# A change to a kernel

A Trainium2 kernel in raw Bass. Each change is traced through the code before it is run; then its result is given, and at the end why.

## The inputs

From the reference program:

~~~python
kernel_name = 'mk_audio_tower_d1_tok_audfeat512_r4_8d91f5'
~~~

The reference program's inputs, by name, type and shape:

~~~text
x: float32 [64, 196, 96]
L0_tok_kv_w: float32 [1152, 96]
L0_tok_kv_g: float32 [1152]
L0_tok_kv_b: float32 [1152]
L0_tok_kv_m: float32 [1152]
L0_tok_kv_v: float32 [1152]
L0_tok_q_w: float32 [384, 96]
L0_tok_q_g: float32 [384]
L0_tok_q_b: float32 [384]
L0_tok_q_m: float32 [384]
L0_tok_q_v: float32 [384]
L0_tok_proj_w: float32 [128, 768]
L0_tok_proj_g: float32 [128]
L0_tok_proj_b: float32 [128]
L0_tok_proj_m: float32 [128]
L0_tok_proj_v: float32 [128]
L0_tok_attention_biases: float32 [12, 196]
L0_tok_bias_idxs: int32 [49, 196]
L0_attn_W_Q: float32 [128, 128]
L0_attn_W_K: float32 [128, 128]
L0_attn_W_V: float32 [128, 128]
L0_attn_W_G: float32 [128, 128]
L0_attn_W_O: float32 [128, 128]
L0_attn_gn_weight: float32 [128]
L0_attn_gn_bias: float32 [128]
L0_ffn_gate_w: float32 [128, 16]
L0_ffn_w1: float32 [16, 128, 512]
L0_ffn_b1: float32 [16, 512]
L0_ffn_w2: float32 [16, 512, 128]
L0_ffn_b2: float32 [16, 128]
L0_ffn_sw1: float32 [128, 512]
L0_ffn_sb1: float32 [512]
L0_ffn_sw2: float32 [512, 128]
L0_ffn_sb2: float32 [128]
~~~

## The kernel

This version passes the check below. Parts that the changes do not touch are left out, as marked.

~~~python
import math
from contextlib import ExitStack
import numpy as np
import concourse.bass as bass
from concourse import mybir
F32 = mybir.dt.float32
BF16 = mybir.dt.bfloat16
I32 = mybir.dt.int32
ALU = mybir.AluOpType
ACT = mybir.ActivationFunctionType
AX = mybir.AxisListType
ds = bass.ds
B, RES, STRIDE = 64, 14, 2
N = RES * RES
# ... lines 15 to 25 left out
T2 = 2 * NQ
# ... lines 27 to 30 left out
TG = 4
NG = NP // TG
GT = TG * T2
E = 16
HID = 512
HC = HID // 128
CAP = T // E
TH = CAP // 2
EC = 8
ROW = D + E
SA, SB_ = -(-CAP // 16), 16
SLOTS = SA * SB_
RING = 4
EG = 8
def chunk_rows(c):
    return min(CR, ROWS - c * CR)
def build(nc, d, out):
    with ExitStack() as ctx:
        tok_scope = ExitStack()
        scope = [ctx]
        def sb(name, shape, dt=F32):
            return scope[0].enter_context(nc.sbuf_tensor(name, shape, dt))
        def sem(name):
            return ctx.enter_context(nc.semaphore(name))
        bank = [ctx.enter_context(nc.psum_tensor(f"bank{k}", [128, 512], F32)) for k in range(8)]
        s_bank, t_bank, m_bank = bank[0:3], bank[3:5], bank[5:8]
        prob_rows = nc.dram_tensor("prob_rows", [T, ROW], F32).ap()
        list_d = nc.dram_tensor("list_scratch", [E, SLOTS], F32).ap()
        bias_d = nc.dram_tensor("bias_scratch", [3, H, NQ * N], F32).ap()
        ident = sb("ident", [128, 128])
        w_q, w_k, w_o = (sb(n, [D, D]) for n in ("w_q", "w_k", "w_o"))
        w_vg = sb("w_vg", [D, 2 * D])
        head_mask = sb("head_mask", [D, RH])
        decay = sb("decay", [T2, RH, T2])
        gn_w, gn_b = sb("gn_w", [T2, D]), sb("gn_b", [T2, D])
        gate_w = sb("gate_w", [D, E])
        sw1, sw2 = sb("sw1", [D, HID]), sb("sw2", [128, HC, D])
        sb1, sb2 = sb("sb1", [128, HC]), sb("sb2", [T2, D])
        same_expert = sb("same_expert", [128, 128])
        before = sb("before", [128, 128])
        iota_slot = sb("iota_slot", [T2, SB_])
# ... lines 72 to 77 stand in the diff
        bias_cols = sb("bias_cols", [HALF, 2, H])
        q_w = sb("q_w", [KD, H, C])
        k_w = sb("k_w", [KD, H, C])
        par_qk = sb("par_qk", [KD, 4, 2 * H])
        s_qk = sb("s_qk", [KD, 2, 2 * H])
        q_aug = sb("q_aug", [KD, H, CA])
        k_aug = sb("k_aug", [KD, H, CA])
        qk_mat = sb("qk_mat", [CA, H, CA])
        par_v = sb("par_v", [128, 4, DH + D])
        s_v = sb("s_v", [128, 2, DH + D])
        v_w = sb("v_w", [C, DH])
        v_aug = sb("v_aug", [CA, H, VD + 1])
        proj = sb("proj", [128, DH // 128, D])
        idx_f = sb("idx_f", [HALF, 2, 7 * N], I32)
        onehot = [sb(f"onehot{p}", [HALF, 2, 7 * N], BF16) for p in range(2)]
        bias_rest = sb("bias_rest", [HALF, 2, H])
        bias_parts = sb("bias_parts", [HALF, 2, 3, 32], BF16)
        bias_out = sb("bias_out", [96, 2, 7 * N])
        bias_neg = sb("bias_neg", [CR, CH, N])
        bias_low = sb("bias_low", [CR, 2, CH, N])
        x_t = [sb(f"x_t{p}", [CA, 2 * N]) for p in range(2)]
        x_n = [sb(f"x_n{p}", [HALF, 4, CA]) for p in range(2)]
        g_t = sb("g_t", [CA, 2, ROWS])
        probs = sb("probs", [CR, 2, CH, N])
        neg_max = sb("neg_max", [CR, 2, CH])
        p_t = sb("p_t", [HALF, 2, ROWS])
        px_t = sb("px_t", [CA, H, T2])
        o_rec = sb("o_rec", [T2, 2, H // 2])
        o_sb = sb("o_sb", [T2, DH])
        o_u = sb("o_u", [T2, DH])
        o_a = sb("o_a", [T2, DH])
        three = sb("three", [T2, 1])
# ... lines 110 to 121 left out
        stats2 = sb("stats2", [T2, TG, 6])
        mean_var2 = sb("mean_var2", [T2, TG, 2])
        mean_all, rstd_all = sb("mean_all", [T2, NP]), sb("rstd_all", [T2, NP])
        hn = [sb(f"hn{p}", [T2, TG, D]) for p in range(2)]
        ret_scope = ExitStack()
        scope[0] = ret_scope
        ln_t = sb("ln_t", [D, GT])
        k_t = sb("k_t", [D, GT])
        v_sb = sb("v_sb", [T2, TG, D])
        gate_all = sb("gate_all", [T2, NP, D])
        q_heads = [sb(f"q_heads{p}", [D, RH, T2]) for p in range(2)]
        sc_tmp = sb("sc_tmp", [T2, RH // 2, T2])
        sc = [sb(f"sc{p}", [T2, RH, T2]) for p in range(2)]
        ret = sb("ret", [T2, TG * RH, RD])
        ret_c = sb("ret_c", [T2, TG * RH, RD])
        ret_sq = sb("ret_sq", [T2, TG * RH, RD])
        ret_n = sb("ret_n", [T2, TG, D])
        gmean = sb("gmean", [T2, TG * RH])
        gstd = sb("gstd", [T2, TG * RH])
        z = [sb(f"z{p}", [T2, TG, D]) for p in range(2)]
        z_t = [sb(f"z_t{p}", [D, GT]) for p in range(2)]
        ret_scope.close()
        scope[0] = ctx
        prob_j = sb("prob_j", [T2, TG, E * EC])
        xp = sb("xp", [128, GT])
        thr = sb("thr", [128, 1], I32)
        digit = sb("digit", [128, 2, 3], I32)
        cand, mask, flip = (sb(n, [128, 3], I32) for n in ("cand", "mask", "flip"))
        cnt = sb("cnt", [128, 3])
        above, equal, scan_e, sel, scan_s = (sb(n, [128, GT]) for n in ("above", "equal", "scan_e", "sel", "scan_s"))
        col = sb("col", [128, 4])
        hid = [sb(f"hid{p}", [128, HC, GT]) for p in range(2)]
# ... lines 154 to 159 stand in the diff
        hot_b = sb("hot_b", [T2, TG, EC, E, SB_], BF16)
        list_t = sb("list_t", [EG * SA, 2, EG, SB_])
        list_s = sb("list_s", [EG * SA, 2, SB_])
        list_r = sb("list_r", [2 * E, TH])
        idx_all = sb("idx_all", [TH, 2 * E], I32)
        idx2 = [sb(f"idx2{p}", [TH, 2], I32) for p in range(RING)]
        tok = [[sb(f"tok{p}{s}", [TH, ROW]) for s in range(2)] for p in range(RING)]
        tok_t = [sb(f"tok_t{p}", [D, CAP]) for p in range(2)]
        w1 = [sb(f"w1{p}", [D, HID]) for p in range(RING)]
        w2 = [sb(f"w2{p}", [128, HC, D]) for p in range(RING)]
        b1 = [sb(f"b1{p}", [128, HC]) for p in range(RING)]
        b2 = [sb(f"b2{p}", [TH, D]) for p in range(RING)]
        ehid = [sb(f"ehid{p}", [128, HC, CAP]) for p in range(2)]
        y = [[sb(f"y{p}{s}", [TH, D]) for s in range(2)] for p in range(RING)]
        small_in, wts2_in = sem("small_in"), sem("wts2_in")
        names = ("step ln_step gn_step stat_step var_ready std_ready ln_ready lt_ready lt_copied q_ready k_ready k_copied vg_ready vg_copied qm_made "
# ... lines 176 to 189 stand in the diff
        tok_in = [sem(f"tok_in{p}") for p in range(RING)]
        ew_in = [sem(f"ew_in{p}") for p in range(RING)]
        out_rows = out.rearrange("(i p) c -> p i c", p=T2)
        const_in = sem("const_in")
        wts_in = sem("wts_in")
        idx_in = [sem(f"idx_in{p}") for p in range(2)]
        bias_back = sem("bias_back")
        bias_stored = [sem(f"bias_stored{p}") for p in range(2)]
        ones_set = sem("ones_set")
        x_in = [sem(f"x_in{p}") for p in range(2)]
        set_dve = sem("set_dve")
        set_act = sem("set_act")
        bank_read, parts_done = sem("bank_read"), sem("parts_done")
        mat_ready = sem("mat_ready")
        mat_copied = sem("mat_copied")
        hot_made = sem("hot_made")
        bias_mm = sem("bias_mm")
        bias_copied = sem("bias_copied")
        g_ready, g_copied = sem("g_ready"), sem("g_copied")
        s_ready, s_taken = sem("s_ready"), sem("s_taken")
        ttr_done, exp_done = sem("ttr_done"), sem("exp_done")
        t_ready, pt_copied = sem("t_ready"), sem("pt_copied")
        px_ready, px_copied = sem("px_ready"), sem("px_copied")
        o_ready, o_read, o_rec_done = sem("o_ready"), sem("o_read"), sem("o_rec_done")
        u_ready, a_ready = sem("u_ready"), sem("a_ready")
        at_ready, at_copied = sem("at_ready"), sem("at_copied")
        h_ready, h_copied = sem("h_ready"), sem("h_copied")
        dve_waited, pool_waited = sem("dve_waited"), sem("pool_waited")
        idx_flat = d["idx"].rearrange("q k -> (q k)")
        W7 = 7 * N
        def row_of_h(g):
            return h_all[:, g, :]
        with nc.Block() as block:
            @block.sync
            def _(sp):
# ... lines 225 to 251 left out
                for part, o in ((0, bias_neg[:]), (1, bias_low[:, 0]), (2, bias_low[:, 1])):
                    flat = bias_d[part].rearrange("h (q k) -> (h q) k", k=N)
                    sp.dma_start(o[:, 0:CH - 1, :], flat[0:(CH - 1) * CR].rearrange("(c p) k -> p c k", p=CR)).then_inc(bias_back, 16)
                    sp.dma_start(o[0:chunk_rows(CH - 1), CH - 1, :], flat[(CH - 1) * CR:ROWS]).then_inc(bias_back, 16)
                for o, n in ((w_q, "w_q"), (w_k, "w_k"), (w_vg, "w_vg"), (w_o, "w_o"), (head_mask, "head_mask"), (decay, "decay"),
                             (gate_w, "gate_w"), (sw1, "sw1"), (sw2, "sw2"), (sb1, "sb1"), (same_expert, "same_expert"),
                             (before, "before"), (iota_slot, "iota_slot"), (tok_col, "tok_col"), (tile_num, "tile_num"), (diag, "diag")):
# ... lines 259 to 280 left out
                sp.wait_ge(list_done, 1)
                sp.dma_start(list_d.rearrange("(g e) (a b) -> (e a) g b", g=2, a=SA), list_s[:]).then_inc(list_out, 16)
# ... lines 283 to 291 left out
            def _(pool):
# ... lines 293 to 297 left out
                    nc.gpsimd.memset(x_n[p][:, :, C:CA], 1.0).then_inc(ones_set, 1)
                pool.wait_ge(h_copied, NP)
                pool.wait_ge(wts2_in, WTS2)
                def decay_b(g, u, first=False):
                    k = TG * g + u
                    pool.wait_ge(sb_copied, k + 1)
                    if not (first and u < 2):
                        pool.wait_ge(pv_ready, k - 1)
                    nc.gpsimd.tensor_tensor(sc[u % 2][:, RH // 2:RH, :], sc_tmp[:], decay[:, RH // 2:RH, :], ALU.mult).then_inc(sb_done, 1)
                def squares(g):
                    pool.wait_ge(c_ready, g + 1)
                    nc.gpsimd.tensor_tensor(ret_sq[:], ret_c[:], ret_c[:], ALU.mult).then_inc(sq_ready, 1)
                def gate_input(g):
                    pool.wait_ge(gn_ready, g + 1)
                    nc.gpsimd.tensor_tensor(ret_n[:], ret_n[:], gn_w[:].unsqueeze(1).to_broadcast([T2, TG, D]), ALU.mult).then_inc(pool_step, 1)
                    pool.wait_ge(pool_step, 2 * g + 1)
                    nc.gpsimd.tensor_tensor(ret_n[:], ret_n[:], gn_b[:].unsqueeze(1).to_broadcast([T2, TG, D]), ALU.add).then_inc(pool_step, 1)
                    pool.wait_ge(pool_step, 2 * g + 2)
                    zg = gate_all[:, ds(TG * g, TG), :]
                    nc.gpsimd.tensor_tensor(zg, ret_n[:], zg, ALU.add).then_inc(z_done, 1)
                for u in range(TG):
                    decay_b(0, u, first=True)
                with pool.Fori(1, NG) as g:
                    decay_b(g, 0)
                    decay_b(g, 1)
                    squares(g - 1)
                    decay_b(g, 2)
                    decay_b(g, 3)
                    gate_input(g - 1)
                squares(NG - 1)
                gate_input(NG - 1)
                with pool.Fori(0, NG // 2) as j:
# ... lines 330 to 335 stand in the diff
                pool.wait_ge(sb2_added, 1)
                with pool.Fori(0, NG // 2) as j:
                    for p in range(2):
                        add_residual(2 * j + p, p)
                def gather(e, p):
                    nc.gpsimd.tensor_copy(idx2[p][:, 0:1], idx_all[:, ds(e, 1)])
                    nc.gpsimd.tensor_copy(idx2[p][:, 1:2], idx_all[:, ds(e + E, 1)]).then_inc(idx_copied, 1)
                    pool.wait_ge(idx_copied, e + 1)
                    pool.sem_inc(pool_waited, 1)
                    for s in range(2):
                        nc.gpsimd.indirect_dma_start(out=tok[p][s][:], out_offset=None, in_=prob_rows,
                                                     in_offset=bass.IndirectOffsetOnAxis(ap=idx2[p][:, s:s + 1], axis=0)).then_inc(tok_in[p], 16)
                pool.wait_ge(table_out, 16)
                pool.wait_ge(lr_done, 1)
                for e in range(RING - 1):
                    gather(e, e)
                for p in range(2):
                    pool.wait_ge(out_sent[p], 16 * NG // 2)
                def before_scattered(e):
                    if not (isinstance(e, int) and e == 0):
                        pool.wait_ge(scattered, 32 * e)
                def scatter(e, p):
                    pool.wait_ge(y_done, 2 * e + 2)
                    pool.sem_inc(pool_waited, 1)
                    for s in range(2):
                        nc.gpsimd.indirect_dma_start(out=out, out_offset=bass.IndirectOffsetOnAxis(ap=idx2[p][:, s:s + 1], axis=0),
                                                     in_=y[p][s][:], in_offset=None, compute_op=ALU.add).then_inc(scattered, 16)
                def step_expert(e, p):
                    before_scattered(e)
                    gather(e + RING - 1, (p - 1) % RING)
                    scatter(e, p)
                for e in range(RING):
# ... lines 368 to 376 left out
            def _(act):
                for k in range(7):
                    if k >= 2:
                        act.wait_ge(bias_stored[k % 2], 48 * (k // 2))
                    for n in range(4):
                        act.wait_ge(bias_mm, 4 * k + n + 1)
                        last = nc.scalar.mul(bias_out[:, k % 2, n * 343:(n + 1) * 343], s_bank[n % 2][0:96, 0:343], -1.0)
# ... lines 384 to 503 left out
                    if not first:
                        act.wait_ge(lg_ready, g - 1)
                    nc.scalar.copy(hn_g[p][:], bank[2 * p][:, 0:GT]).then_inc(hng_copied, 1)
                    nc.scalar.copy(hn_t[:, ds(GT * g, GT)], bank[2 * p][:, 0:GT]).then_inc(hnt_copied, 1)
                def take_logits(g, p):
                    act.wait_ge(lg_ready, g + 1)
                    nc.scalar.copy(logit[:, ds(TG * g, TG), :], bank[1 + 2 * p][0:T2, 0:TG * E].rearrange("p (u e) -> p u e", u=TG)).then_inc(lg_done, 1)
                copy_hnt(0, 0, True)
                copy_hnt(1, 1, True)
                take_logits(0, 0)
                with act.Fori(1, NG // 2) as j:
                    for p in range(2):
                        copy_hnt(2 * j + p, p)
                        take_logits(2 * j + p - 1, 1 - p)
                take_logits(NG - 1, 1)
                act.wait_ge(lx_ready, 1)
                nc.scalar.activation(logit[:], logit[:], ACT.Exp).then_inc(le_ready, 1)
                def gelu_shared(g, p, first=False):
                    for c in range(HC):
                        act.wait_ge(sh_ready, HC * g + c + 1)
                        if c == 0 and not first:
                            act.wait_ge(shy_ready, g - 1)
                        nc.scalar.activation(hid[p][:, c, :], bank[c][:, 0:GT], ACT.Gelu_apprx_tanh, bias=sb1[:, c:c + 1]).then_inc(sh_gelu, 1)
                def take_shared(g, p, first=False):
                    act.wait_ge(shy_ready, g + 1)
                    if not first:
                        act.wait_ge(out_sent[p], 16 * ((g - p) // 2) if isinstance(g, int) else 8 * (g - p))
                    nc.scalar.copy(out_g[p][:], bank[5 + 2 * p][0:T2, :].rearrange("p (u c) -> p u c", u=TG)).then_inc(shy_taken, 1)
                for g in range(2):
                    gelu_shared(g, g, True)
                    take_shared(g, g, True)
                with act.Fori(1, NG // 2) as j:
# ... lines 536 to 541 stand in the diff
                def gelu_expert(e, p):
                    for c in range(HC):
                        act.wait_ge(eh_ready, 2 * e + c // 2 + 1)
                        nc.scalar.activation(ehid[p % 2][:, c, :], bank[1 + c // 2][:, (c % 2) * CAP:(c % 2 + 1) * CAP], ACT.Gelu_apprx_tanh,
                                             bias=b1[p][:, c:c + 1]).then_inc(eh_gelu, 1)
                copy_tt(0, 0)
                with act.Fori(0, E // RING - 1) as j:
                    for p in range(RING):
                        gelu_expert(RING * j + p, p)
                        copy_tt(RING * j + p + 1, 1 - p % 2)
                for p in range(RING - 1):
                    gelu_expert(E - RING + p, p)
                    copy_tt(E - RING + p + 1, 1 - p % 2)
                gelu_expert(E - 1, RING - 1)
            @block.vector
            def _(dve):
                done = [0]
                def setup(ins):
                    done[0] += 1
                    ins.then_inc(set_dve, 1)
                    return done[0]
                def hot(k):
                    dve.wait_ge(idx_in[k % 2], 16 * (k // 2 + 1))
                    if k >= 2:
                        dve.wait_ge(bias_mm, 4 * (k - 1))
                    nc.vector.tensor_scalar(onehot[k % 2][:, 0, :], idx_f[:, k % 2, :], iota_off[:, 0:1], None, ALU.is_equal)
                    nc.vector.tensor_scalar(onehot[k % 2][:, 1, :], idx_f[:, k % 2, :], iota_off[:, 1:2], None, ALU.is_equal).then_inc(hot_made, 1)
                dve.wait_ge(const_in, 32)
                nc.vector.memset(bias_parts[:], 0.0).then_inc(parts_done, 1)
                dve.wait_ge(parts_done, 1)
                nc.vector.tensor_copy(bias_parts[:, :, 0, 0:H], bias_cols[:]).then_inc(parts_done, 1)
                dve.wait_ge(parts_done, 2)
# ... lines 574 to 580 left out
                for k in range(3):
                    hot(k)
# ... lines 583 to 585 left out
                for n, (s, par) in enumerate(((s_qk, par_qk), (s_v, par_v))):
                    dve.wait_ge(set_act, n + 1)
                    dve.wait_ge(set_dve, setup(nc.vector.reciprocal(s[:, 0, :], s[:, 0, :])))
                    dve.wait_ge(set_dve, setup(nc.vector.tensor_tensor(s[:, 0, :], s[:, 0, :], par[:, 0, :], ALU.mult)))
                    dve.wait_ge(set_dve, setup(nc.vector.tensor_tensor(s[:, 1, :], s[:, 0, :], par[:, 2, :], ALU.mult)))
                    dve.wait_ge(set_dve, setup(nc.vector.tensor_tensor(s[:, 1, :], par[:, 1, :], s[:, 1, :], ALU.subtract)))
                    hot(3 + n)
                for o, w, n in ((q_aug, q_w, 0), (k_aug, k_w, H)):
                    setup(nc.vector.tensor_tensor(o[:, :, 0:C], w[:], s_qk[:, 0, n:n + H].unsqueeze(2).to_broadcast([KD, H, C]), ALU.mult))
                    setup(nc.vector.tensor_copy(o[:, :, C], s_qk[:, 1, n:n + H]))
                dve.wait_ge(set_dve, done[0])
                setup(nc.vector.tensor_scalar(q_aug[:], q_aug[:], -(KD ** -0.5), None, ALU.mult))
                hot(5)
                setup(nc.vector.tensor_tensor(v_aug[0:C, :, 0:VD], v_w[:].rearrange("c (h e) -> c h e", h=H),
                                              s_v[0:C, 0, 0:DH].rearrange("c (h e) -> c h e", h=H), ALU.mult))
# ... lines 601 to 603 left out
                setup(nc.vector.tensor_tensor(proj[:], proj[:], s_v[:, 0, DH:DH + D].unsqueeze(1).to_broadcast([128, DH // 128, D]), ALU.mult))
                dve.wait_ge(set_dve, done[0])
                setup(nc.vector.tensor_scalar(proj[:], proj[:], 1.0 / 6.0, None, ALU.mult))
                setup(nc.vector.memset(three[:], 3.0))
                assert done[0] == SETUP_STEPS
                hot(6)
# ... lines 610 to 612 left out
                def add_bias(k, kp, first=False, chunks=range(CH)):
                    if not first and 0 in chunks:
                        dve.wait_ge(t_ready, 3 * k - 3)
                    for c in chunks:
# ... lines 617 to 620 left out
                        ins = nc.vector.tensor_tensor_reduce(
                            out=probs[0:m, kp, c, :], in0=s_bank[c // 2][0:m, (c % 2) * N:(c % 2 + 1) * N],
                            in1=bias_neg[0:m, c, :], scale=1.0, scalar=3.0e38, op0=ALU.add, op1=ALU.min,
# ... lines 624 to 636 left out
                def take_o(i, first=False):
                    for a in range(2):
# ... lines 639 to 644 left out
                        nc.vector.tensor_tensor(o_sb[:, a * 6 * VD:(a + 1) * 6 * VD].rearrange("p (h e) -> p h e", h=6),
                                                o[:, :, 0:VD], o_rec[:, a, :].unsqueeze(2).to_broadcast([T2, 6, VD]), ALU.mult).then_inc(o_read, 1)
                def take_h(i):
                    dve.wait_ge(h_ready, i + 1)
                    nc.vector.tensor_tensor(row_of_h(i), m_bank[2][0:T2, 0:D], s_v[0:T2, 1, DH:DH + D], ALU.add).then_inc(h_copied, 1)
                def hard_swish(i, first=False):
# ... lines 651 to 653 left out
                    nc.vector.scalar_tensor_tensor(out=o_a[:], in0=o_u[:], scalar=6.0, in1=o_sb[:], op0=ALU.min, op1=ALU.mult).then_inc(a_ready, 1)
# ... lines 655 to 679 left out
                for part in range(2):
                    nc.vector.tensor_tensor(bias_neg[:, 0:CH - 1], bias_neg[:, 0:CH - 1], bias_low[:, part, 0:CH - 1], ALU.add).then_inc(parts_done, 1)
                    m = chunk_rows(CH - 1)
                    nc.vector.tensor_tensor(bias_neg[0:m, CH - 1], bias_neg[0:m, CH - 1], bias_low[0:m, part, CH - 1], ALU.add).then_inc(parts_done, 1)
# ... lines 684 to 704 left out
                def normalise(g, first=False):
# ... lines 706 to 710 left out
                    for u in range(TG):
                        ins = nc.vector.tensor_scalar(ln[:, u, :], h_all[:, ds(TG * g + u, 1), :].rearrange("p a c -> p (a c)"),
                                                      mean_var[:, u, 0:1], rstd[:, u:u + 1], ALU.subtract, ALU.mult)
                    ins.then_inc(ln_ready, 1)
                def group_norm_a(g):
                    dve.wait_ge(ret_copied, g + 1)
                    nc.vector.tensor_reduce(gmean[:], ret[:], AX.X, ALU.add).then_inc(gn_step, 1)
                    dve.wait_ge(gn_step, GN1 * g + 1)
                    nc.vector.tensor_scalar(gmean[:], gmean[:], 1.0 / RD, None, ALU.mult).then_inc(gn_step, 1)
                    dve.wait_ge(gn_step, GN1 * g + 2)
                    nc.vector.tensor_tensor(ret_c[:], ret[:], gmean[:].unsqueeze(2).to_broadcast([T2, TG * RH, RD]), ALU.subtract).then_inc(c_ready, 1)
                def group_norm_b(g):
                    dve.wait_ge(sq_ready, g + 1)
                    nc.vector.tensor_reduce(gstd[:], ret_sq[:], AX.X, ALU.add).then_inc(gn_step, 1)
                    dve.wait_ge(gn_step, GN1 * g + 3)
                    nc.vector.tensor_scalar(gstd[:], gstd[:], 1.0 / RD, EPS, ALU.mult, ALU.add).then_inc(gvar_ready, 1)
                def group_norm_c(g, first=False):
# ... lines 728 to 732 left out
                    nc.vector.tensor_tensor(ret_n[:].rearrange("p u (h r) -> p (u h) r", h=RH), ret_c[:],
                                            gstd[:].unsqueeze(2).to_broadcast([T2, TG * RH, RD]), ALU.mult).then_inc(gn_ready, 1)
                def spread_q(g, u, first=False):
# ... lines 736 to 740 left out
                    nc.vector.tensor_tensor(q_heads[u % 2][:], bank[1][:, u * T2:(u + 1) * T2].unsqueeze(1).to_broadcast([D, RH, T2]),
                                            head_mask[:].unsqueeze(2).to_broadcast([D, RH, T2]), ALU.mult).then_inc(qm_made, 1)
                def decay_a(g, u, first=False):
# ... lines 744 to 747 left out
                    nc.vector.tensor_tensor(sc[u % 2][:, 0:RH // 2, :], bank[5][0:T2, 0:GT].rearrange("p (h t) -> p h t", h=TG),
                                            decay[:, 0:RH // 2, :], ALU.mult).then_inc(sa_done, 1)
# ... lines 750 to 781 left out
                def residual(g, p):
                    dve.wait_ge(wo_ready, g + 1)
                    hg = h_all[:, ds(TG * g, TG), :]
                    nc.vector.tensor_tensor(hg, bank[1 + 2 * p][0:T2, :].rearrange("p (u c) -> p u c", u=TG), hg, ALU.add).then_inc(h2_done, 1)
# ... lines 786 to 810 left out
                def second_norm(g, p, first=False):
# ... lines 812 to 814 left out
                    for u in range(TG):
                        ins = nc.vector.tensor_scalar(hn[p][:, u, :], h_all[:, ds(TG * g + u, 1), :].rearrange("p a c -> p (a c)"),
                                                      mean_all[:, ds(TG * g + u, 1)], rstd_all[:, ds(TG * g + u, 1)], ALU.subtract, ALU.mult)
# ... lines 818 to 825 left out
                def then(ins):
                    m[0] += 1
                    ins.then_inc(step, 1)
                    dve.wait_ge(step, m[0])
                dve.wait_ge(lg_done, NG)
                then(nc.vector.tensor_reduce(lmax[:], logit[:], AX.X, ALU.max))
                nc.vector.tensor_tensor(logit[:], logit[:], lmax[:].unsqueeze(2).to_broadcast([T2, NP, E]), ALU.subtract).then_inc(lx_ready, 1)
                dve.wait_ge(le_ready, 1)
                then(nc.vector.tensor_reduce(lsum[:], logit[:], AX.X, ALU.add))
                then(nc.vector.reciprocal(lsum[:], lsum[:]))
                dve.wait_ge(rows_copied, NG)
                nc.vector.tensor_tensor(rows[:, :, D:ROW], logit[:], lsum[:].unsqueeze(2).to_broadcast([T2, NP, E]), ALU.mult).then_inc(pr_ready, 1)
# ... lines 838 to 845 left out
                then(nc.vector.tensor_copy(xp[:], bank[4][:, 0:GT]))
                nc.vector.tensor_tensor(h_all[:], h_all[:], sb2[:].unsqueeze(1).to_broadcast([T2, NP, D]), ALU.add).then_inc(sb2_added, 1)
                n_steps = m[0]
                SEARCH = 7
                def search(q, base):
                    nc.vector.tensor_tensor(cand[:], thr[:].to_broadcast([128, 3]), digit[:, 0, :], ALU.bitwise_or).then_inc(step, 1)
                    dve.wait_ge(step, base + 1)
                    for k, hits in enumerate((above, equal, sel)):
                        ins = nc.vector.tensor_scalar(hits[:], xp[:], cand[:, k:k + 1].bitcast(F32), None, ALU.is_ge, ALU.add, accum_out=cnt[:, k:k + 1])
                    ins.then_inc(cnt_ready, 1)
                    dve.wait_ge(tot_ready, q + 1)
                    nc.vector.tensor_scalar(mask[:], bank[6][:, 0:3], CAP - 0.5, -1.0, ALU.is_ge, ALU.mult).then_inc(step, 1)
                    dve.wait_ge(step, base + 2)
                    nc.vector.tensor_tensor(flip[:], mask[:], digit[:, 1, :], ALU.bitwise_and).then_inc(step, 1)
                    dve.wait_ge(step, base + 3)
                    nc.vector.tensor_tensor(thr[:], thr[:], flip[:, 0:1], ALU.bitwise_xor).then_inc(step, 1)
                    nc.vector.tensor_tensor(flip[:, 1:2], flip[:, 1:2], flip[:, 2:3], ALU.bitwise_xor).then_inc(step, 1)
                    nc.vector.tensor_scalar(digit[:], digit[:], 2, None, ALU.logical_shift_right).then_inc(step, 1)
                    dve.wait_ge(step, base + 5)
                    nc.vector.tensor_tensor(thr[:], thr[:], flip[:, 1:2], ALU.bitwise_xor).then_inc(step, 1)
                    dve.wait_ge(step, base + 7)
                for q in range(2):
                    search(q, n_steps + SEARCH * q)
                with dve.Fori(1, NG) as g:
                    for q in range(2):
                        search(2 * g + q, n_steps + SEARCH * (2 * g + q))
                m[0] += 2 * SEARCH * NG
                t_f = thr[:].bitcast(F32)
                nc.vector.tensor_scalar(above[:], xp[:], t_f, None, ALU.is_gt, ALU.add, accum_out=col[:, 0:1])
                then(nc.vector.tensor_scalar(equal[:], xp[:], t_f, None, ALU.is_equal))
                then(nc.vector.tensor_tensor_scan(scan_e[:], equal[:], equal[:], 0.0, ALU.add, ALU.bypass))
                nc.vector.tensor_copy(col[:, 1:2], scan_e[:, GT - 1:GT]).then_inc(col_ready, 1)
                dve.wait_ge(off_ready, 1)
                then(nc.vector.tensor_scalar(col[:, 2:3], bank[6][:, 8:9], -1.0, float(CAP), ALU.mult, ALU.add))
                then(nc.vector.tensor_tensor(col[:, 2:3], col[:, 2:3], bank[6][:, 16:17], ALU.subtract))
                then(nc.vector.scalar_tensor_tensor(out=sel[:], in0=scan_e[:], scalar=col[:, 2:3], in1=equal[:], op0=ALU.is_le, op1=ALU.mult))
                then(nc.vector.tensor_tensor(sel[:], sel[:], above[:], ALU.add))
                then(nc.vector.tensor_tensor_scan(scan_s[:], sel[:], sel[:], 0.0, ALU.add, ALU.bypass))
                nc.vector.tensor_copy(col[:, 3:4], scan_s[:, GT - 1:GT]).then_inc(col_ready, 1)
                dve.wait_ge(off_ready, 2)
                then(nc.vector.tensor_scalar(col[:, 2:3], bank[6][:, 24:25], -256.0, None, ALU.add))
# ... lines 887 to 910 stand in the diff
                nc.vector.tensor_copy(idx_all[:], bank[6][0:TH, 0:2 * E]).then_inc(lr_done, 1)
                def take_y(e, p, first=False):
                    dve.wait_ge(ey_ready, e + 1)
                    dve.wait_ge(ew_in[p], 64 * (e // RING + 1) if isinstance(e, int) else 16 * (e - p) + 64)
                    if not first:
                        dve.wait_ge(scattered, 32 * (e - RING + 1))
                    for s in range(2):
                        nc.vector.tensor_tensor(y[p][s][:], bank[3][0:TH, s * D:(s + 1) * D], b2[p][:], ALU.add).then_inc(ey_taken, 1)
                    for s in range(2):
                        dve.wait_ge(ey_taken, 2 * e + s + 1)
                        nc.vector.tensor_scalar(y[p][s][:], y[p][s][:], tok[p][s][:, ds(D + e, 1)], None, ALU.mult).then_inc(y_done, 1)
                for e in range(RING):
                    take_y(e, e, first=True)
                with dve.Fori(1, E // RING) as j:
                    for p in range(RING):
                        take_y(RING * j + p, p)
            @block.tensor
            def _(pe):
                pe.wait_ge(parts_done, 6)
                for k in range(7):
                    pe.wait_ge(hot_made, k + 1)
                    for n in range(4):
                        if 4 * k + n >= 2:
                            pe.wait_ge(bank_read, 4 * k + n - 1)
                        for s in range(2):
                            ins = nc.tensor.matmul(s_bank[n % 2][0:96, 0:343], bias_parts[:, s].rearrange("p a b -> p (a b)"),
                                                   onehot[k % 2][:, s, n * 343:(n + 1) * 343], start=(s == 0), stop=(s == 1))
                        ins.then_inc(bias_mm, 1)
                pe.wait_ge(set_dve, SETUP_STEPS)
                for h in range(H):
                    ins = nc.tensor.matmul(m_bank[h // 4][0:CA, (h % 4) * CA:(h % 4 + 1) * CA], q_aug[:, h, :], k_aug[:, h, :], start=True, stop=True)
                    if h % 4 == 3:
# ... lines 943 to 1081 left out
                def scores(g, u, first=False):
# ... lines 1083 to 1086 left out
                    for a, (taken, ready) in enumerate(((sa_done, sa_ready), (sb_copied, sb_ready))):
                        if not (first and u == 0):
                            pe.wait_ge(taken, k)
                        nc.tensor.matmul(bank[5 + a][0:T2, 0:GT], k_t[:, u * T2:(u + 1) * T2], q_heads[u % 2][:, 4 * a:4 * a + 4, :],
                                         start=True, stop=True).then_inc(ready, 1)
# ... lines 1092 to 1182 left out
                ins.then_inc(xp_ready, 1)
                def shared(g, p, first=False):
                    def total(q):
                        pe.wait_ge(cnt_ready, 2 * g + q + 1)
                        nc.tensor.matmul(bank[6][:, 0:3], same_expert[:], cnt[:], start=True, stop=True).then_inc(tot_ready, 1)
                    for c in range(HC):
                        if not first:
                            pe.wait_ge(sh_gelu, HC * (g - 1) + c + 1)
                        nc.tensor.matmul(bank[c][:, 0:GT], sw1[:, c * 128:(c + 1) * 128], hn_t[:, ds(GT * g, GT)], start=True, stop=True).then_inc(sh_ready, 1)
                    total(0)
                    pe.wait_ge(sh_gelu, HC * g + HC)
                    if not first:
                        pe.wait_ge(shy_taken, g)
                    for u in range(TG):
                        for c in range(HC):
                            ins = nc.tensor.matmul(bank[5 + 2 * p][0:T2, u * D:(u + 1) * D], hid[p][:, c, u * T2:(u + 1) * T2], sw2[:, c, :],
                                                   start=(c == 0), stop=(c == HC - 1))
                    ins.then_inc(shy_ready, 1)
                    total(1)
                pe.wait_ge(xp_ready, 1)
                shared(0, 0, first=True)
                shared(1, 1)
                with pe.Fori(1, NG // 2) as j:
                    for p in range(2):
                        shared(2 * j + p, p)
                pe.wait_ge(col_ready, 1)
                nc.tensor.matmul(bank[6][:, 8:9], same_expert[:], col[:, 0:1], start=True, stop=True)
                nc.tensor.matmul(bank[6][:, 16:17], before[:], col[:, 1:2], start=True, stop=True).then_inc(off_ready, 1)
                pe.wait_ge(col_ready, 2)
                nc.tensor.matmul(bank[6][:, 24:25], before[:], col[:, 3:4], start=True, stop=True).then_inc(off_ready, 1)
                pe.wait_ge(slot_ready, 1)
# ... lines 1214 to 1226 stand in the diff
                ins.then_inc(list_ready, 1)
                pe.wait_ge(list_in, 32)
                nc.tensor.transpose(bank[6][0:TH, 0:2 * E], list_r[:], ident[0:2 * E, 0:2 * E]).then_inc(lr_ready, 1)
                def turn_tok(e, p):
                    pe.wait_ge(tok_in[p], 32 * (e // RING + 1) if isinstance(e, int) else (32 // RING) * (e - p) + 32)
                    for s in range(2):
                        ins = nc.tensor.transpose(bank[0][:, s * TH:(s + 1) * TH], tok[p][s][:, 0:D], ident[0:TH, 0:TH])
                    ins.then_inc(tt_ready, 1)
                def hidden(e, p, first=False):
                    pe.wait_ge(ew_in[p], 64 * (e // RING + 1) if isinstance(e, int) else 16 * (e - p) + 64)
                    pe.wait_ge(tt_copied, e + 1)
                    for c in range(HC):
                        if not first and c % 2 == 0:
                            pe.wait_ge(eh_gelu, HC * (e - 1) + c + 2)
                        ins = nc.tensor.matmul(bank[1 + c // 2][:, (c % 2) * CAP:(c % 2 + 1) * CAP], w1[p][:, c * 128:(c + 1) * 128], tok_t[p % 2][:],
                                               start=True, stop=True)
                        if c % 2:
                            ins.then_inc(eh_ready, 1)
                def output(e, p, first=False):
                    pe.wait_ge(eh_gelu, HC * e + HC)
                    if not first:
                        pe.wait_ge(ey_taken, 2 * e)
                    for s in range(2):
                        for c in range(HC):
                            ins = nc.tensor.matmul(bank[3][0:TH, s * D:(s + 1) * D], ehid[p % 2][:, c, s * TH:(s + 1) * TH], w2[p][:, c, :],
                                                   start=(c == 0), stop=(c == HC - 1))
                    ins.then_inc(ey_ready, 1)
                turn_tok(0, 0)
                hidden(0, 0, first=True)
                turn_tok(1, 1)
                hidden(1, 1)
# ... lines 1258 to 1275 left out
def constants():
# ... lines 1277 to 1283 left out
    same = r[:, None] // EC == r[None, :] // EC
    return {
# ... lines 1286 to 1289 left out
        "iota_slot": np.tile(np.arange(SB_, dtype=f), (T2, 1)),
        "tok_col": np.arange(T2, dtype=f)[:, None],
        "tile_num": np.tile((TG * np.arange(EC)[None, :] + np.arange(TG)[:, None]).astype(f)[None], (T2, 1, 1)),
        "diag": np.repeat((np.arange(EG * SA)[:, None] // SA == np.arange(EG)[None, :]).astype(f)[:, :, None], SB_, 2),
    }
def kernel(**inputs):
# ... lines 1296 to 1302 left out
    arrays = {
# ... lines 1304 to 1317 left out
        "sw2": a["L0_ffn_sw2"].reshape(HC, 128, D).transpose(1, 0, 2),
        "sb1": a["L0_ffn_sb1"].reshape(HC, 128).T, "sb2": a["L0_ffn_sb2"],
        "w1": a["L0_ffn_w1"], "w2": a["L0_ffn_w2"].reshape(E, HC, 128, D).transpose(0, 2, 1, 3),
        "b1": a["L0_ffn_b1"].reshape(E, HC, 128).transpose(0, 2, 1), "b2": a["L0_ffn_b2"],
# ... lines 1322 to 1335 left out
~~~

## The check

Each version is built for the chip and then run in the instruction-level simulator with its race detector on. The run must end, and the outputs must be finite and agree with the reference within bounds. A version can fail by a data race, a semaphore race, a deadlock, NaN or inf, wrong values, a read of memory that it has not written, or a refusal by the build. The simulator fills memory that was never written with NaN and refuses most reads of bytes that still belong to an earlier tile. The race detector takes semaphore waits and drains, with what follows from them, as order. Queue order serves between TensorE's matmuls and transposes, except in the row-tile case below; on another engine it does not order a compute instruction's write after an earlier compute instruction's read, whatever the distance. It also counts as data races, when nothing orders them, two engines on one PSUM bank and 32-partition quadrant, reads included; two matmuls from different row tiles of one tiling mode into one bank and quadrant; and two Pool instructions in which different Q7 cores both read or both write the same 16 partitions, the cores being counted from each operand's start partition. A wait on an engine's compute instruction covers its earlier compute instructions. Most reads of SBUF or PSUM bytes last written under another tensor's name are refused, padding included.

## Change 1, to the kernel above

~~~diff
--- before.py
+++ after.py
@@ -72,6 +72,8 @@
         tok_col = sb("tok_col", [T2, 1])
         tile_num = sb("tile_num", [T2, TG, EC])
         diag = sb("diag", [EG * SA, EG, SB_])
+        iota_bf = sb("iota_bf", [T2, SB_], BF16)
+        tile_bf = sb("tile_bf", [T2, TG, EC], BF16)
         h_all = sb("h_all", [T2, NP, D])
         scope[0] = tok_scope
         iota_off = sb("iota_off", [HALF, 2])
@@ -154,6 +156,7 @@
         out_g = [sb(f"out_g{p}", [T2, TG, D]) for p in range(2)]
         slot = sb("slot", [T2, TG, 128], I32)
         slot_a, slot_b = sb("slot_a", [T2, TG, 128], I32), sb("slot_b", [T2, TG, 128], I32)
+        slot_ah, slot_bh = sb("slot_ah", [T2, TG, 128], BF16), sb("slot_bh", [T2, TG, 128], BF16)
         hot_a = sb("hot_a", [T2, TG, EC, E, SA], BF16)
         hot_at = sb("hot_at", [T2, TG, EC, E, SA], BF16)
         hot_ap = sb("hot_ap", [T2, TG, EC, E, SA], BF16)
@@ -176,14 +179,14 @@
                  "sa_ready sb_ready sb_copied sa_done sb_done pv_ready ret_copied c_ready sq_ready gvar_ready gstd_ready gn_ready "
                  "pool_step z_done zs_ready zt_ready zt_copied wo_ready h2_done stats_done sb2_added l_var l_std hn_ready hnt_ready hnt_copied hng_copied "
                  "rows_copied lg_ready lg_done lx_ready le_ready pr_ready xp_ready xp_copied sh_ready sh_gelu shy_ready shy_taken out_ready "
-                 "cnt_ready tot_ready col_ready off_ready slot_ready slot_taken hot_ready list_ready list_done lr_ready lr_done "
+                 "cnt_ready tot_ready col_ready off_ready slot_ready slot_taken hot_ready made place_ready tables_made list_ready list_done lr_ready lr_done "
                  "table_out list_out list_in idx_copied tt_ready tt_copied eh_ready eh_gelu ey_ready ey_taken y_done "
                  "scattered").split()
         (step, ln_step, gn_step, stat_step, var_ready, std_ready, ln_ready, lt_ready, lt_copied, q_ready, k_ready, k_copied, vg_ready, vg_copied, qm_made,
          sa_ready, sb_ready, sb_copied, sa_done, sb_done, pv_ready, ret_copied, c_ready, sq_ready, gvar_ready, gstd_ready, gn_ready,
          pool_step, z_done, zs_ready, zt_ready, zt_copied, wo_ready, h2_done, stats_done, sb2_added, l_var, l_std, hn_ready, hnt_ready, hnt_copied, hng_copied,
          rows_copied, lg_ready, lg_done, lx_ready, le_ready, pr_ready, xp_ready, xp_copied, sh_ready, sh_gelu, shy_ready, shy_taken, out_ready,
-         cnt_ready, tot_ready, col_ready, off_ready, slot_ready, slot_taken, hot_ready, list_ready, list_done, lr_ready, lr_done,
+         cnt_ready, tot_ready, col_ready, off_ready, slot_ready, slot_taken, hot_ready, made, place_ready, tables_made, list_ready, list_done, lr_ready, lr_done,
          table_out, list_out, list_in, idx_copied, tt_ready, tt_copied, eh_ready, eh_gelu, ey_ready, ey_taken, y_done,
          scattered) = (sem(n) for n in names)
         out_sent = [sem(f"out_sent{p}") for p in range(2)]
@@ -330,6 +333,8 @@
                     for p in range(2):
                         pool.wait_ge(hn_ready, 2 * j + p + 1)
                         nc.gpsimd.tensor_copy(rows[:, ds(TG * (2 * j + p), TG), 0:D], hn[p][:]).then_inc(rows_copied, 1)
+                nc.gpsimd.tensor_copy(iota_bf[:], iota_slot[:]).then_inc(tables_made, 1)
+                nc.gpsimd.tensor_copy(tile_bf[:], tile_num[:]).then_inc(tables_made, 1)
                 def add_residual(g, p):
                     pool.wait_ge(shy_taken, g + 1)
                     nc.gpsimd.tensor_tensor(out_g[p][:], out_g[p][:], h_all[:, ds(TG * g, TG), :], ALU.add).then_inc(out_ready, 1)
@@ -536,6 +541,9 @@
                     for p in range(2):
                         gelu_shared(2 * j + p, p)
                         take_shared(2 * j + p, p)
+                for j in range(TG):
+                    act.wait_ge(made, 2 * j + 1)
+                    nc.scalar.mul(hot_ap[:, j].rearrange("p c e a -> p c (e a)"), hot_a[:, j].rearrange("p c e a -> p c (e a)"), tok_col[:, 0:1]).then_inc(place_ready, 1)
                 def copy_tt(e, p):
                     act.wait_ge(tt_ready, e + 1)
                     nc.scalar.copy(tok_t[p][:], bank[0][:, 0:CAP]).then_inc(tt_copied, 1)
@@ -887,24 +895,32 @@
                 nc.vector.scalar_tensor_tensor(out=scan_e[:], in0=scan_s[:], scalar=col[:, 2:3], in1=sel[:], op0=ALU.add, op1=ALU.mult).then_inc(slot_ready, 1)
                 dve.wait_ge(slot_taken, 1)
                 then(nc.vector.tensor_scalar(slot[:], bank[4][0:T2, :].rearrange("p (j m) -> p j m", j=TG), 255.0, None, ALU.add))
-                nc.vector.tensor_scalar(slot_a[:], slot[:], 4, None, ALU.logical_shift_right)
+                nc.vector.tensor_scalar(slot_a[:], slot[:], 4, None, ALU.logical_shift_right).then_inc(step, 1)
+                m[0] += 1
                 then(nc.vector.tensor_scalar(slot_b[:], slot[:], SB_ - 1, None, ALU.bitwise_and))
-                for j in range(TG):
-                    for o, a, w in ((hot_a, slot_a, SA), (hot_b, slot_b, SB_)):
+                nc.vector.tensor_copy(slot_ah[:], slot_a[:]).then_inc(step, 1)
+                m[0] += 1
+                then(nc.vector.tensor_copy(slot_bh[:], slot_b[:]))
+                def one_hot(j):
+                    for o, a, w in ((hot_a, slot_ah, SA), (hot_b, slot_bh, SB_)):
                         nc.vector.tensor_tensor(o[:, j], a[:, j, :].rearrange("p (e c) -> p c e", e=E).unsqueeze(3).to_broadcast([T2, EC, E, w]),
-                                                iota_slot[:, 0:w].unsqueeze(1).unsqueeze(1).to_broadcast([T2, EC, E, w]), ALU.is_equal).then_inc(step, 1)
-                m[0] += 2 * TG
-                dve.wait_ge(step, m[0])
-                for j in range(TG):
-                    flat = hot_a[:, j].rearrange("p c e a -> p c (e a)")
-                    nc.vector.tensor_scalar(hot_ap[:, j].rearrange("p c e a -> p c (e a)"), flat, tok_col[:, 0:1], None, ALU.mult)
-                    nc.vector.tensor_tensor(hot_at[:, j].rearrange("p c e a -> p c (e a)"), flat,
-                                            tile_num[:, j, :].unsqueeze(2).to_broadcast([T2, EC, E * SA]), ALU.mult).then_inc(hot_ready, 1)
+                                                iota_bf[:, 0:w].unsqueeze(1).unsqueeze(1).to_broadcast([T2, EC, E, w]), ALU.is_equal).then_inc(made, 1)
+                def times_tile(j):
+                    dve.wait_ge(made, 2 * j + 1)
+                    nc.vector.tensor_tensor(hot_at[:, j].rearrange("p c e a -> p c (e a)"), hot_a[:, j].rearrange("p c e a -> p c (e a)"),
+                                            tile_bf[:, j, :].unsqueeze(2).to_broadcast([T2, EC, E * SA]), ALU.mult).then_inc(hot_ready, 1)
+                dve.wait_ge(tables_made, 2)
+                one_hot(0)
+                for j in range(1, TG):
+                    one_hot(j)
+                    times_tile(j - 1)
+                times_tile(TG - 1)
                 dve.wait_ge(list_ready, 1)
-                lb = bank[5][0:EG * SA, :].rearrange("p (g k m) -> p g k m", g=2, k=2)
-                lt = list_t[:].rearrange("p g e b -> p g (e b)")
-                then(nc.vector.tensor_scalar(lt, lb[:, :, 1, :], float(T2), None, ALU.mult))
-                then(nc.vector.tensor_tensor(lt, lb[:, :, 0, :], lt, ALU.add))
+                for g in range(2):
+                    then(nc.vector.tensor_scalar(list_t[:, g].rearrange("p e b -> p (e b)"), bank[2 * g + 1][0:EG * SA, 0:128], float(T2), None, ALU.mult))
+                for g in range(2):
+                    lt = list_t[:, g].rearrange("p e b -> p (e b)")
+                    then(nc.vector.tensor_tensor(lt, bank[2 * g][0:EG * SA, 0:128], lt, ALU.add))
                 then(nc.vector.tensor_tensor(list_t[:], list_t[:], diag[:].unsqueeze(1).to_broadcast([EG * SA, 2, EG, SB_]), ALU.mult))
                 nc.vector.tensor_reduce(list_s[:], list_t[:].rearrange("p g e b -> p g b e"), AX.X, ALU.add).then_inc(list_done, 1)
                 dve.wait_ge(lr_ready, 1)
@@ -1214,13 +1230,13 @@
                 for j in range(TG):
                     ins = nc.tensor.transpose(bank[4][0:T2, j * 128:(j + 1) * 128], scan_e[:, j * T2:(j + 1) * T2], ident[:])
                 ins.then_inc(slot_taken, 1)
-                pe.wait_ge(hot_ready, TG)
-                pe.wait_ge(shy_taken, NG)
-                for g in range(2):
-                    for k, hot in enumerate((hot_ap, hot_at)):
-                        for j in range(TG):
+                pe.wait_ge(sh_gelu, HC * NG)
+                for j in range(TG):
+                    for k, (hot, ready) in enumerate(((hot_ap, place_ready), (hot_at, hot_ready))):
+                        pe.wait_ge(ready, j + 1)
+                        for g in range(2):
                             for c in range(EC):
-                                ins = nc.tensor.matmul(bank[5][0:EG * SA, (2 * g + k) * 128:(2 * g + k + 1) * 128],
+                                ins = nc.tensor.matmul(bank[2 * g + k][0:EG * SA, 0:128],
                                                        hot[:, j, c, g * EG:(g + 1) * EG, :].rearrange("p e a -> p (e a)"),
                                                        hot_b[:, j, c, g * EG:(g + 1) * EG, :].rearrange("p e b -> p (e b)"),
                                                        start=(j == 0 and c == 0), stop=(j == TG - 1 and c == EC - 1))
~~~

### Trace

1. The diff, in order.
 - New tensors `iota_bf` [T2,16] and `tile_bf` [T2,4,8], BF16.
 - New tensors `slot_ah`, `slot_bh` [T2,4,128], BF16, 1 KiB per partition each.
 - New semaphores `made`, `place_ready`, `tables_made`, added to both lists.
 - Pool: two copies, `iota_slot` to `iota_bf` and `tile_num` to `tile_bf`, each incrementing `tables_made`.
 - ACT: four `nc.scalar.mul` from `hot_a[:, j]` to `hot_ap[:, j]` with scale `tok_col`, after `made >= 2j+1`, each incrementing `place_ready`.
 - DVE: int-to-bf16 copies of the slot digits. `one_hot(j)` makes two `made` increments, and `times_tile(j)` makes one `hot_ready` increment. The final list arithmetic reads banks 0 to 3.
 - PE: waits for `sh_gelu`, then per j and per table waits `place_ready` or `hot_ready`. The results go to `bank[2 * g + k]` instead of four column ranges of bank 5.

2. Semaphore names. Both lists insert `made place_ready tables_made` between `hot_ready` and `list_ready`. The tuple order therefore matches the string order, and no name is swapped.

3. The Pool tables. Are their sources loaded? Pool passed `pool.wait_ge(wts2_in, WTS2)` near its start, and `iota_slot` and `tile_num` are in the sync engine's weight list. Which semaphore each one increments is in lines left out. DVE waits `tables_made >= 2` before the first `one_hot`, so both copies are ordered before their readers. The two Pool copies write different tensors and do not depend on each other. All values (0..15 and 0..31) are exact in bf16.

4. The digit chain on DVE. `slot` is finished by `then`. `slot_a` then increments `step` with `m[0] += 1`, and `then(slot_b)` waits for a count that includes both. The `slot_ah` and `slot_bh` copies follow the same form, ending in a wait on the full count. An unselected token gives 255, so its digits are 15 and 15. T = 8 * GT follows from 128 rows of GT covering 16 experts, so SA depends on CAP. With T2 = 98, CAP is 196 and SA is 13, so digit 15 matches no row of `hot_a`, as before. This closes on values and on order.

5. ACT's multiplication. Its input `hot_a[:, j]` is written by the first instruction of `one_hot(j)`, which brings `made` to 2j+1. The wait values are 1, 3, 5 and 7, which is right for j = 0..3. The scale is a [T2,1] pointer and the output is SBUF bf16; the Trainium skill's ScalarE page allows a per-partition scale. `tok_col` up to 97 is exact in bf16. `times_tile(j)` on DVE uses the same wait for the same tensor, and two readers of `hot_a` do not conflict.

6. PE, banks. Banks 0 to 3 were last used by `shared`, whose output GELU reads from `bank[c]`. The last `sh_gelu` value is HC * NG, exactly what PE waits for, so ACT's reads of banks 0 to 3 are over. Bank 5 is not written here any more, so the removed `shy_taken` wait has no bank to protect in this block. Each bank holds one accumulation group. `start` is true only at j = 0, c = 0, and `stop` only at j = 3, c = 7. Between these, PE moves among four banks, so no `first_mm` clears another group's bits. The Trainium skill's PSUM page says that flag clears the 2 KiB bank of its output, which holds only that group here.

7. PE, operands. Each matmul reads two SBUF tensors: `hot[:, j, c, ...]` and `hot_b[:, j, c, ...]`. Who orders the write of `hot_b[:, j]` before this? On DVE the sequence of `made` is:
 - hot_a(0): 1
 - hot_b(0): 2
 - hot_a(1): 3
 - hot_b(1): 4, then `times_tile(0)` gives `hot_ready` 1
 - hot_a(2): 5, hot_b(2): 6, then `hot_ready` 2
 - hot_a(3): 7, hot_b(3): 8, then `hot_ready` 3, and finally `hot_ready` 4.

8. A middle trip, j = 1. Before it PE has waited `hot_ready >= 1` in trip j = 0, k = 1. That increment comes from `times_tile(0)`, which follows `one_hot(1)` on DVE. A wait on an engine's compute instruction covers its earlier compute instructions, so hot_b(1) is complete. The last trip, j = 3, has `hot_ready >= 3` behind it, which covers hot_b(3) likewise.

9. The first trip, j = 0, k = 0. PE waits `sh_gelu` and `place_ready >= 1`. That increment comes from ACT's first `mul`, and ACT waited `made >= 1`. That is the completion of hot_a(0) only; hot_b(0) is the next DVE instruction, value 2. PE never waits on `made`, and `hot_ready` is first waited for at k = 1, after sixteen matmuls that read `hot_b[:, 0]`. Does an earlier wait help? `slot_ready` and `sh_gelu` concern earlier work, and nothing earlier on DVE writes `hot_b`. So no edge runs from the write of `hot_b[:, 0]` to PE's first reads.

10. Does timing hide it? hot_b(0) has 128 * 16 = 2048 elements per partition. The innermost step of its slot operand is 0, so the fast mode's unit-step condition fails. By the skill's VectorE figures that is about 2.3 µs. ACT's `mul` has 128 * 13 = 1664 elements, about 1.7 µs, and starts at the same moment as hot_b(0). PE may then start while DVE still writes. The detector in any case needs an order, and there is none.

11. The remaining places. DVE's list arithmetic waits `list_ready`, after the last matmul. Each operation has at most one PSUM input, and `then` orders the writes of `list_t`. `turn_tok` reuses bank 0 only after `list_in`, which follows `list_done`, so DVE's reads of banks 0 to 3 are finished. The growth in SBUF is about 2.1 KiB per partition, and the full sum cannot be formed.

12. Weighing. The new banks, digits and counts close. The one open access is PE's read of `hot_b[:, 0]` in the `hot_ap` matmuls, protected only by a wait that reaches `made = 1`. It is unordered on every schedule; stale or NaN data would be a consequence of the same gap. The forecast is a data race between DVE's write and PE's read of `hot_b`.

Verdict before the run: it fails with a data race (chance of passing: 4 in 100).

### Result

The version read memory that it had not written, or went out of bounds.

~~~text
RuntimeError: Attempt to read data for sbuf tensor hot_b (id: 128) accessed memory that's potentially conflicting with
  - p_t (line 52, 
~~~

## Trying a fix

Step 9 found this: no wait of PE reaches `made` = 2, which marks `hot_b[:, 0]` written. The message names a read of `hot_b` (id 128) whose bytes still count as `p_t` (line 52, where the text is cut). PE must wait for the `hot_b` increment before its first matmul.

~~~diff
--- before.py
+++ after.py
@@ -1233,4 +1233,5 @@
                 pe.wait_ge(sh_gelu, HC * NG)
                 for j in range(TG):
+                    pe.wait_ge(made, 2 * j + 2)
                     for k, (hot, ready) in enumerate(((hot_ap, place_ready), (hot_at, hot_ready))):
                         pe.wait_ge(ready, j + 1)
~~~

In trip j the count 2j+2 is the completion of `hot_b[:, j]`, so every matmul now follows the write it reads. The counts 2, 4, 6 and 8 are all reached without DVE waiting on PE, so no cycle arises, and later increments of `made` follow the counted ones on DVE. Space is unchanged. What remains is a second fault behind the first: the shifted SBUF layout, or the table loads in left-out lines. Both look less likely than a pass. Chance of passing: 88 in 100.

The patched version passed the check.

The run confirms that this one wait closes the refused read; a chip did not run it. It cures the fault and gives up no part of the change. At j = 1 to 3 it adds no order: `hot_ready` j, awaited a trip earlier, already covers hot_b(j). Two corrections. "no wait of PE reaches `made` = 2": `hot_ready` 1 does, but after sixteen matmuls. "without DVE waiting on PE": DVE waits for `slot_taken`, which precedes these waits on PE, so no cycle forms.

## Why change 1 failed

The rule that decides the result is the check's own: most reads of SBUF or PSUM bytes last written under another tensor's name are refused, and this read of `hot_b` is one of them. It needs no race report.

Before the change, `dve.wait_ge(step, m[0])` stood after all the one-hots and before the products, and `pe.wait_ge(hot_ready, TG)` before every matmul.

A chip would be harmed too: the Trainium skill's overview says that engines synchronize only through semaphores. By step 10's figures the multiply ends before the `hot_b` write does, so PE could read parts of `hot_b[:, 0]` not yet written, and stale operands could enter the lists (not run).

The trace in hindsight. Steps 7 to 9 reached the real cause. Step 12 went wrong: "The forecast is a data race between DVE's write and PE's read of `hot_b`", with NaN or stale data ranked as a mere consequence. It assumed that the race detector would speak first and did not ask what `hot_b` holds before its first write.

Step 10 had already computed that PE may start while DVE still writes. `hot_b` has no earlier writer in the printed code, and `p_t` is declared after `scope[0] = tok_scope`, a scope whose bytes can be reused. Together with the check's rule this pointed to the refused read, should PE's read come before that write. That the two tensors overlap is known only from the message.

The deciding steps 7, 8 and 9 hold when recounted. The trace named no second fault, and the patched version showed none.

To carry over. When one wait for all products is split into per-table waits, list both matmul operands and find a wait covering each on every trip, the first included. If the uncovered one has never been written and timing puts the reader first, expect a refused read, not a race report.
